# A change to a kernel

A Trainium2 kernel in raw Bass. Each change is traced through the code before it is run; then its result is given, and at the end why.

## The inputs

From the reference program:

~~~python
kernel_name = 'mk_gnn_resnorm_d4_gnn_r8_202e2d'
~~~

The reference program's inputs, by name, type and shape:

~~~text
x: float32 [256, 768]
src: int32 [4096]
dst: int32 [4096]
edge_type_3: int32 [4096]
L0_gnn_query_embs: float32 [8, 64, 768]
L0_gnn_W_rel1: float32 [3, 768, 768]
L0_gnn_W_root1: float32 [768, 768]
L0_gnn_b1: float32 [768]
L0_gnn_W_rel2: float32 [3, 768, 768]
L0_gnn_W_root2: float32 [768, 768]
L0_gnn_b2: float32 [768]
L0_gnn_Wg: float32 [768, 1536]
L0_gnn_bg: float32 [768]
L0_gnn_Wq: float32 [768, 1536]
L0_gnn_bq: float32 [768]
L1_gnn_W1: float32 [768, 768]
L1_gnn_b1: float32 [768]
L1_gnn_W2: float32 [768, 768]
L1_gnn_b2: float32 [768]
L2_gnn_W: float32 [768, 768]
L2_gnn_b: float32 [768]
L3_gnn_W1: float32 [3, 768, 768]
L3_gnn_q1: float32 [768, 4]
L3_gnn_k1: float32 [768, 4]
L3_gnn_b1: float32 [768]
L3_gnn_W2: float32 [3, 768, 768]
L3_gnn_q2: float32 [768, 1]
L3_gnn_k2: float32 [768, 1]
L3_gnn_b2: float32 [768]
~~~

## The kernel

This version passes the check below. Parts that the changes do not touch are left out, as marked.

~~~python
from contextlib import ExitStack
import concourse.bass as bass
from concourse import mybir
P = 128
N = 256
NM = N // P
F = 768
FC = F // P
FH = F // 2
E = 4096
EC = E // P
R = 3
# ... lines 13 to 17 left out
JS = NB // NJ
STEPS = B * JS
HEADS = (4, 1)
BANKS = 8
RAW = 3
RING = FC
HOT = 4
ATT = 4
# ... lines 26 to 40 left out
WEIGHTS = ["WgT_q"]
GATE_AT = []
# ... lines 43 to 49 left out
BY_POOL = [WEIGHTS.index(_n) for _n in ("WgT_q", "W1_1", "W2_0")]
# ... lines 51 to 93 left out
def build(nc, a, out):
    ctx = ExitStack()
    with ctx:
        def sem(name):
            return ctx.enter_context(nc.semaphore(name))
        def sb(name, shape, dt=F32, stack=ctx):
            return stack.enter_context(nc.sbuf_tensor(name, shape, dt))
        raw = sb("weight_raw", [P, RAW, F])
        Wr = sb("weight_split", [P, RING, 2, F], F32R)
        HA = sb("colsA", [P, 2, FC, N], F32R)
        HB = sb("colsB", [P, 2, FC, N], F32R)
        QX = sb("qi_cols", [P, 2, FC, N], F32R)
        TY = sb("y_rows", [P, NM, F])
        Hf = sb("h_cols", [P, FC, N])
        Acnt = sb("edge_counts", [P, NM, R, N])
        AnT = sb("mean_weights_T", [P, 2, NM, R, N], F32R)
        AgT = sb("gcn_weights_T", [P, 2, NM, N], F32R)
        ident = sb("ident", [P, P])
        sel = sb("gate_select", [P, JS, P], F32R)
# ... lines 113 to 119 stand in the diff
        idxf = sb("edge_floats", [P, 3, EC])
        comb = sb("edge_rel_src", [P, EC])
        cnt = sb("counts", [P, NM, 8])
        stat = sb("bn_stats", [P, NM, 2, 6])
        mv = sb("mean_var", [P, NM, 4])
        smx = sb("softmax_small", [P, NM, 4, HEADS[0]])
        epsc = sb("eps", [P, 1])
        scratch = sb("scratch", [P, 1])
        with ExitStack() as stage:
            Mt = sb("gate_moving", [P, B, 2, F], F32R, stage)
# ... lines 130 to 146 left out
        with ExitStack() as stage:
            sb("moving_stays_1", [P, B, 2, F], F32R, stage)
            Y = sb("products", [P, 2, NM, R, F], F32R, stage)
        with ExitStack() as stage:
            U = sb("edge_scores", [P, NM, HEADS[0], R, N], F32, stage)
# ... lines 152 to 156 left out
        with ExitStack() as stage:
            Yg = sb("gcn_products", [P, 2, 2, NM, F], F32R, stage)
# ... lines 159 to 163 left out
        alpha = att[:, 0, :, :].rearrange("p h f -> p (h f)").rearrange("p (c n) -> p c n", c=FC)
        thT = att[:, 1, :, :].rearrange("p h f -> p (h f)").rearrange("p (c n) -> p c n", c=FC)
        wq_rows = [TY[:, 0, :], TY[:, 1, :], att[:, 0, 1, :]]
# ... lines 167 to 175 left out
        def psum(name, width, parts=P):
            return ps[0:parts, NUMBER[name] % BANKS, 0:width]
        tile_full = sem("tile_full")
        drained = {"A": sem("drained_by_act"), "V": sem("drained_by_dve")}
        raw_in = [sem(f"raw_in{s}") for s in range(RAW)]
        high_made = sem("high_made")
        low_by_pool = sem("low_by_pool")
        low_by_dve = sem("low_by_dve")
        chunks_used = sem("chunks_used")
# ... lines 185 to 215 left out
        qk_split = sem("qk_split")
# ... lines 217 to 223 left out
        var_ready = sem("var_ready")
# ... lines 225 to 238 left out
        def wait_drained(eng, *names):
            most = {}
            for name in names:
                e = "A" if KIND[name] == "A" else "V"
                most[e] = max(most.get(e, 0), DRAINS[name])
            for e, n in most.items():
                eng.wait_ge(drained[e], n)
        def wait_split(eng, n):
            i = (n - 1) // FC
            same = sum((k in BY_POOL) == (i in BY_POOL) for k in range(i))
            eng.wait_ge(low_by_pool if i in BY_POOL else low_by_dve, same * FC + (n - 1) % FC + 1)
        def wait_full(eng, name):
            eng.wait_ge(tile_full, NUMBER[name] + 1)
        def place_hg(queue, m):
            for q in range(B // NM):
                b = m * (B // NM) + q
                for part in range(2):
                    rows = hg[q * NB:(q + 1) * NB, part, m, :].bitcast(F32)
                    queue.dma_start(Mt[(2 + part) * LH:(3 + part) * LH, b, :, :].bitcast(F32),
                                    rows.unsqueeze(1).broadcast_to([NB, 2, F])).then_inc(hg_in[b], 16)
        @block.sync
        def _(sp):
# ... lines 261 to 263 left out
            def load_until(i, chunk=0):
                while loaded[0] < min(i * FC + chunk, len(WEIGHTS) * FC):
                    j = loaded[0]
                    if j >= RAW:
                        wait_split(sp, j - RAW + 1)
                    w = a[WEIGHTS[j // FC]].rearrange("(c p) n -> p c n", p=P)
                    sp.dma_start(raw[:, j % RAW, :], w[:, j % FC, :]).then_inc(raw_in[j % RAW], 16)
                    loaded[0] += 1
# ... lines 272 to 277 left out
            for k in range(2):
                sp.dma_start(qk[k][:, :, :], a[f"qk{k}"]).then_inc(small_in, 16)
# ... lines 280 to 285 left out
            for g in range(2):
                load_until(GATE_AT[g] - 1, RAW)
# ... lines 288 to 290 left out
                load_until(GATE_AT[g], RAW)
                for m in range(NM):
                    wait_drained(sp, ("hg", g, m, 1))
                    place_hg(sp, m)
                load_until(GATE_AT[g], 2 * RAW)
                with sp.Fori(1, B // 2) as i2:
                    for u in range(2):
                        sp.wait_ge(prod_ready, i2 * (4 * JS) + (4 + 2 * (STEPS * g + JS * (u - 1))))
                        place_q(g, i2 * 2 + u, u)
            load_until(GATE_AT[1] + 3, RAW)
            sp.wait_ge(gate_added, FC + 1)
            sp.dma_start(xrows[:, :, :], a["x"].rearrange("(m p) f -> p m f", p=P)).then_inc(x_rows_in, 16)
            for k in range(2):
                sp.dma_start(brow[:, k, :], a[f"brow{k}"].partition_broadcast(P)).then_inc(brow_in, 16)
            load_until(WEIGHTS.index("gcn3"))
            sp.wait_ge(xplus_ready, 1)
            sp.dma_start(brow[:, 0, :], a["brow2"].partition_broadcast(P)).then_inc(brow_in, 16)
            load_until(WEIGHTS.index("W1_0"), RAW)
            sp.wait_ge(xplus_ready, 2)
            sp.dma_start(brow[:, 1, :], a["brow3"].partition_broadcast(P)).then_inc(bias1_in, 16)
            load_until(len(WEIGHTS))
# ... lines 312 to 316 left out
        def _(pool):
            pool.iota(iota_i[:, :], [[1, F]], base=0, channel_multiplier=0).then_inc(iota_made, 1)
            pool.memset(ident[:, :], 0.0).then_inc(const_made, 1)
# ... lines 320 to 331 left out
            for k in range(2):
                c = slice(3 * k, 3 * k + 3)
                pool.tensor_tensor(qT[1][:, c, :], q_raw[:, c, :], qT[0][:, c, :], ALU.subtract).then_inc(q_split, 1)
                pool.wait_ge(q_split, k + 1)
            def split_weight(i):
                for c in range(FC):
                    j = i * FC + c
                    pool.wait_ge(high_made, j + 1)
                    pool.tensor_tensor(Wr[:, c, 1, :], raw[:, j % RAW, :], Wr[:, c, 0, :], ALU.subtract).then_inc(
                        low_by_pool, 1)
                    wait_split(pool, j + 1)
            split_weight(BY_POOL[0])
            pool.wait_ge(bg_high, 1)
            pool.tensor_tensor(bg[:, 1, :], bg_raw[:, :], bg[:, 0, :], ALU.subtract).then_inc(bg_split, 1)
            pool.wait_ge(bg_split, 1)
            pool.wait_ge(x_high, 1)
            pool.tensor_tensor(HB[:, 1, :, :], x_raw[:, :, :], HB[:, 0, :, :], ALU.subtract).then_inc(x_split, 1)
            wait_drained(pool, ("qg", 3, 1))
            wait_full(pool, ("AgT", 1))
# ... lines 351 to 358 left out
            for g in range(2):
# ... lines 360 to 364 left out
                with pool.Fori(0, STEPS // ATT) as i:
                    for k in range(ATT):
                        pool.wait_ge(prod_ready, i * (2 * ATT) + (4 + 2 * (STEPS * g + k + 1)))
                        pool.tensor_tensor(att[:, k, 0, :], att[:, k, 0, :], att[:, k, 1, :], ALU.add).then_inc(
                            halves_added, 1)
                pool.wait_ge(tanh_ready, FC * (g + 1))
                pool.tensor_tensor(thT, thT, Hf[:, :, :], ALU.subtract).then_inc(th_ready, 1)
                for c in range(FC):
                    pool.wait_ge(gate_scaled, FC * g + c + 1)
                    pool.tensor_tensor(alpha[:, c, :], alpha[:, c, :], Hf[:, c, :], ALU.add).then_inc(gate_added, 1)
            for k in range(3):
                pool.wait_ge(x_ready, 2 * NM * (k + 1))
                pool.wait_ge(brow_in, 16 * (2 if k < 2 else 3))
                for m in range(NM):
                    ins = pool.tensor_tensor(xplus[:, m, :], xrows[:, m, :], brow[:, k % 2, :], ALU.add)
                ins.then_inc(xplus_ready, 1)
# ... lines 381 to 384 left out
        def _(pe):
            weight = [0]
            def product(out, x, y, start, stop):
                pe.matmul(out, x[0], y[0], start=start, stop=False, skip_group_check=True)
                pe.matmul(out, x[0], y[1], start=False, stop=False, skip_group_check=True)
                return pe.matmul(out, x[1], y[0], start=False, stop=stop, skip_group_check=True)
            def parts(t, *at):
                return [t[(slice(None), part) + at] for part in range(2)]
            def acquire(name):
# ... lines 394 to 424 stand in the diff
            def four(*name):
                return [name + (m, h) for m in range(NM) for h in range(2)]
            def six(*name):
                return [name + (c,) for c in range(FC)]
            def after(what):
# ... lines 430 to 437 stand in the diff
                wait_drained(pe, ("wq", k, R - 1, 0), ("wq", k, R - 1, 1))
# ... lines 439 to 446 stand in the diff
                for s in range(NM):
                    for r in range(R):
                        acquire(("AnT", s, r))
                        for m in range(NM):
                            mm = pe.transpose(psum(("AnT", s, r), N)[:, m * P:(m + 1) * P],
                                              AnS[:, m, r, s * P:(s + 1) * P], ident[:, :])
                        mm.then_inc(tile_full, 1)
                pe.wait_ge(graph_ready, 2)
                for s in range(NM):
                    acquire(("AgT", s))
                    for m in range(NM):
                        mm = pe.transpose(psum(("AgT", s), N)[:, m * P:(m + 1) * P],
                                          AgS[:, m, s * P:(s + 1) * P], ident[:, :])
                    mm.then_inc(tile_full, 1)
            def edge_chunk(c, u, first, last):
                pe.wait_ge(hot_ready, c + 1)
                for m in range(NM):
                    for h in range(2):
                        mm = pe.matmul(psum(("A", m, h), FH), hot[u][:, F + m * P:F + (m + 1) * P],
                                       hot[u][:, h * FH:(h + 1) * FH], start=first, stop=last,
                                       skip_group_check=True)
                mm.then_inc(hot_used, 1)
# ... lines 469 to 476 left out
            pe.drain().then_inc(tile_full, 4)
# ... lines 478 to 481 left out
            for t in qg_tiles:
                acquire(t)
                for part in range(2):
                    pe.matmul(psum(t, FH), ones[:, :], bg[:, part, t[-1] * FH:(t[-1] + 1) * FH], start=(part == 0),
                              stop=False, skip_group_check=True)
# ... lines 487 to 493 stand in the diff
                        qk_rows(g, r)
                    if g == 0 and r == 0:
                        graph_transposes()
                    rows_product(f"Wrel{g + 1}_{r}", four("Y", g, r), of(HB), after("gate0") if g == 1 and r == 0 else None)
                cols_product(f"Wroot{g + 1}", six("agg", g), HB, last=False)
                wait_drained(pe, ("Y", g, R - 1, NM - 1, 1))
                for t in six("agg", g):
                    f = slice(t[-1] * P, (t[-1] + 1) * P)
                    for n in range(R * NM):
                        r, s = n // NM, n % NM
                        mm = product(psum(t, N), parts(Y, s, r, f), parts(AnT, s, r), False, n == R * NM - 1)
                    mm.then_inc(tile_full, 1)
# ... lines 506 to 508 left out
                def gate_sum(i, k):
                    if k % JS == 0:
                        pe.wait_ge(hg_placed, i * (B // NM) + (B * g + k // JS + 1))
                    for n in range(3):
                        if n < 2:
                            pe.wait_ge(prod_ready, i * STEPS + (2 * (STEPS * g + k) + 1 + n))
                        mm = pe.matmul(gsum[k % 2][:, n * 512:(n + 1) * 512], sel[:, k % JS, :],
                                       Mt_graph[:, bass.ds(i * (B // NM) + k // JS, 1), n * 512:(n + 1) * 512],
                                       start=True, stop=True)
                        if n != 1:
                            mm.then_inc(sum_ready, 1)
                def gate_reduce(k, added):
                    pe.wait_ge(halves_added, added)
                    z = P - NJ - k * NJ
                    for h in range(2):
                        mm = pe.matmul(gqi[h], window[:, z:z + P], att[:, k % ATT, 0, h * FH:(h + 1) * FH],
                                       start=(k == 0), stop=(k == STEPS // NM - 1), skip_group_check=True)
                    mm.then_inc(prods_summed, 1)
                wait_drained(pe, ("wq", g, R - 1, 0), ("wqk", g))
# ... lines 528 to 540 left out
                for c in range(FC):
                    acquire(("qiT", g, c))
                    for m in range(NM):
                        mm = pe.transpose(psum(("qiT", g, c), N)[:, m * P:(m + 1) * P],
# ... lines 545 to 551 stand in the diff
                    acquire(("out", 0, m, h))
                    for c in range(3):
                        mm = pe.transpose(psum(("out", 0, m, h), FH)[:, c * P:(c + 1) * P],
                                          alpha[:, 3 * h + c, m * P:(m + 1) * P], ident[:, :])
                    mm.then_inc(tile_full, 1)
            def to_cols(tiles, rows, ready):
                for m in range(NM):
                    for t in tiles:
                        c = t[-1]
                        if m == 0:
                            acquire(t)
                        if c % (FC // 2) == 0:
                            ready(m, c // (FC // 2))
                        mm = pe.transpose(psum(t, N)[:, m * P:(m + 1) * P], rows[:, m, c * P:(c + 1) * P], ident[:, :])
                        if m == NM - 1:
                            mm.then_inc(tile_full, 1)
            def x_to_cols(k):
                to_cols(six("xT", k), xrows, lambda m, h: pe.wait_ge(x_ready, 2 * (NM * k + m) + h + 1))
# ... lines 570 to 588 stand in the diff
                    if s == 0:
                        acquire(t)
                    wait_drained(pe, ("Yg", 0, s, c // (FC // 2)))
                    mm = product(psum(t, N), parts(Yg, 0, s, slice(c * P, (c + 1) * P)), parts(AgT, s),
# ... lines 593 to 602 stand in the diff
                H, C = HEADS[k], 2 * HEADS[k]
                x = (HB, HA)[k]
                acquire(("KT", k))
                for c in range(FC):
                    wait_drained(pe, ("hT", c) if k else ("xT", 2, c))
                    mm = product(psum(("KT", k), N, R * C), parts(wqk[k], c), parts(x, c), c == 0, c == FC - 1)
                mm.then_inc(tile_full, 1)
                wait_drained(pe, ("KT", k))
                acquire(("QN", k))
                for m in range(NM):
                    mm = pe.transpose(psum(("QN", k), 512)[:, m * R * C:(m + 1) * R * C],
                                      KT[0:R * C, m * P:(m + 1) * P], ident[0:R * C, 0:R * C])
                mm.then_inc(tile_full, 1)
                for i in range((H * R + 1) // 2):
                    acquire(("Kb", k, i))
                    for e in range(2 * i, min(2 * i + 2, H * R)):
                        col = (e % R) * C + H + e // R
                        mm = pe.matmul(psum(("Kb", k, i), 512)[:, (e % 2) * N:(e % 2 + 1) * N],
                                       ident[0:R * C, col:col + 1].broadcast_to([R * C, P]), KT[0:R * C, :],
                                       start=True, stop=True)
                    mm.then_inc(tile_full, 1)
                for r in range(R):
                    rows_product(f"W{k + 1}_{r}", four("Yr", k, r), of(x))
                for m in range(NM):
                    for h in range(H):
                        pe.wait_ge(p_ready, k * NM * HEADS[0] + m * H + h + 1)
                        for s in range(NM):
                            name = ("PT", k, m, h, s)
                            acquire(name)
                            for r in range(R):
                                mm = pe.transpose(psum(name, FH)[:, r * P:(r + 1) * P],
                                                  U[:, m, h, r, s * P:(s + 1) * P], ident[:, :])
                            mm.then_inc(tile_full, 1)
                wait_drained(pe, ("PT", k, NM - 1, H - 1, 0), ("PT", k, NM - 1, H - 1, 1),
                             ("Yr", k, R - 1, NM - 1, 1))
                for m in range(NM):
                    for h in range(2):
                        name = ("att", m, h) if k == 0 else ("out", 3, m, h)
                        acquire(name)
                        D = F // H if k == 0 else FH
                        for e in range(FH // D):
                            head = (2 * h + e) if k == 0 else 0
                            f0 = h * FH + e * D
                            for n in range(R * NM):
                                mm = pe.matmul(psum(name, FH)[:, e * D:(e + 1) * D],
# ... lines 648 to 650 left out
                        mm.then_inc(tile_full, 1)
                if k == 0:
                    to_cols([("hT", c) for c in range(FC)], yrows,
                            lambda m, h: pe.wait_ge(elu_rows, m + 1) if h == 0 else None)
        @block.scalar
        def _(act):
# ... lines 657 to 674 stand in the diff
                wait_full(act, name)
                act.activation(dst, src, ACT.Copy).then_inc(tile_high, 1)
            def four(*name):
                return [name + (m, h) for m in range(NM) for h in range(2)]
            act.wait_ge(q_in, 16)
# ... lines 680 to 686 stand in the diff
            act.activation(HB[:, 0, :, :], x_raw[:, :, :], ACT.Copy).then_inc(x_high, 1)
            for m in range(NM):
# ... lines 689 to 724 stand in the diff
                warm(ACT.Sigmoid)
                def sigmoids(first, end):
                    with act.Fori(first // 2, end // 2) as i:
# ... lines 728 to 732 left out
                def drain_qi(m):
                    act.wait_ge(prods_summed, REDS * g + LAG + STEPS // NM * (m + 1))
                    for h in range(2):
                        ins = act.activation(yrows[:, m, h * FH:(h + 1) * FH], gqi[h], ACT.Copy)
                    ins.then_inc(qi_rows, 1)
# ... lines 738 to 740 left out
                sigmoids(half, STEPS)
                drain_qi(1)
                for c in range(FC):
# ... lines 744 to 752 stand in the diff
                                   bias=bcol[:, 2, c:c + 1]).then_inc(drained["A"], 1)
            def layer_norm_std(k):
                warm(ACT.Sqrt)
                for m in range(NM):
                    act.wait_ge(var_ready, NM * k + m + 1)
                    act.activation(mv[:, m, 2:3], mv[:, m, 1:2], ACT.Sqrt, bias=epsc[:, :]).then_inc(std_ready, 1)
            def drain_x(k):
# ... lines 760 to 766 stand in the diff
            layer_norm_std(0)
            drain_x(0)
            drain_gcn(0, 0)
# ... lines 770 to 779 left out
            for k in range(2):
                H, C = HEADS[k], 2 * HEADS[k]
                drain_copy(("KT", k), KT[0:R * C, :], psum(("KT", k), N, R * C))
                drain_copy(("QN", k), QN[:, :, 0:R * C], psum(("QN", k), NM * R * C).rearrange("p (m c) -> p m c", m=NM))
                wait_drained(act, ("QN", k))
                for i in range((H * R + 1) // 2):
                    wait_full(act, ("Kb", k, i))
                    for e in range(2 * i, min(2 * i + 2, H * R)):
                        h, r = e // R, e % R
                        ins = act.activation(U[:, 0, h, r, :], psum(("Kb", k, i), 512)[:, (e % 2) * N:(e % 2 + 1) * N],
                                             ACT.Identity, bias=QN[:, 0, r * C + h:r * C + h + 1])
                    ins.then_inc(u_ready, 1)
                warm(ACT.Exp)
                def exps(m):
                    act.wait_ge(nmax_ready, NM * k + m + 1)
                    for h in range(H):
# ... lines 796 to 802 stand in the diff
                    for m in range(NM):
                        for h in range(2):
                            drain_copy(("Yr", k, r, m, h), Yf[:, m, r, h * FH:(h + 1) * FH], psum(("Yr", k, r, m, h), FH))
                for m in range(NM):
                    for h in range(H):
                        drain_copy(("PT", k, m, h, 0), PT[:, 0, h, :, m * P:(m + 1) * P],
                                   psum(("PT", k, m, h, 0), FH).rearrange("p (r n) -> p r n", r=R))
                if k == 0:
# ... lines 811 to 813 left out
                    for c in range(FC):
                        split_high(("hT", c), HA[:, 0, c, :], psum(("hT", c), N))
            layer_norm_std(3)
        @block.vector
        def _(dve):
            links = [0]
            def link(ins):
                links[0] += 1
                ins.then_inc(dve_chain, 1)
                dve.wait_ge(dve_chain, links[0])
# ... lines 824 to 842 stand in the diff
            def four(*name):
                return [name + (m, h) for m in range(NM) for h in range(2)]
            def half(t):
                return slice(t[-1] * FH, (t[-1] + 1) * FH)
            def split_cols(t, c, src):
                link(dve.tensor_copy(t[:, 0, c, :], src))
                dve.tensor_tensor(t[:, 1, c, :], src, t[:, 0, c, :], ALU.subtract).then_inc(cols_out, 1)
# ... lines 850 to 873 left out
            for part in range(2):
# ... lines 875 to 878 left out
                dve.tensor_copy(sel[p0:p0 + LH, :, :].rearrange("p j (n l) -> p (j n) l", n=NJ),
                                ident[p0:p0 + LH, p0:p0 + LH].unsqueeze(2).broadcast_to([LH, NB, LH])).then_inc(
                    sel_made, 1)
            for m in range(NM):
                drain_copy(("A", m, 1), Acnt[:, m, :, :].rearrange("p r n -> p (r n)")[:, FH:F], psum(("A", m, 1), FH))
# ... lines 884 to 886 left out
            dve.tensor_scalar(cnt[:, :, 3:4], cnt[:, :, 3:4], 1.0, None, ALU.add).then_inc(deg_ready, 1)
            link(dve.tensor_scalar(cnt[:, :, 4:7], cnt[:, :, 0:R], 1.0, None, ALU.max))
            link(dve.reciprocal(cnt[:, :, 4:7], cnt[:, :, 4:7]))
            for m in range(NM):
                for r in range(R):
                    ins = dve.tensor_scalar(AnS[:, m, r, :], Acnt[:, m, r, :], cnt[:, m, 4 + r:5 + r], None, ALU.mult)
            ins.then_inc(graph_ready, 1)
            link(dve.tensor_tensor(AgS[:, :, :], Acnt[:, :, 0, :], Acnt[:, :, 1, :], ALU.add))
            link(dve.tensor_tensor(AgS[:, :, :], AgS[:, :, :], Acnt[:, :, 2, :], ALU.add))
            for m in range(NM):
                d = AgS[:, m, m * P:(m + 1) * P]
                link(dve.tensor_tensor(d, d, ident[:, :], ALU.add))
            dve.wait_ge(root_ready, 1)
            link(dve.reciprocal(cnt[:, :, 7], cnt[:, :, 7]))
            for m in range(NM):
                ins = dve.tensor_scalar(AgS[:, m, :], AgS[:, m, :], cnt[:, m, 7:8], None, ALU.mult)
# ... lines 903 to 923 stand in the diff
                            for k in range(R):
                                split_low(("AnT", s, k), AnT[:, 1, s, k, :], psum(("AnT", s, k), N), AnT[:, 0, s, k, :])
                        for s in range(NM):
                            wait_full(dve, ("AgT", s))
                            v = psum(("AgT", s), N)
# ... lines 929 to 943 stand in the diff
                with dve.Fori(0, B // 2) as i2:
                    for k in range(2 * JS):
                        u = k // JS
# ... lines 947 to 949 left out
                        for n in range(2):
                            dve.wait_ge(sig_ready, i2 * (4 * JS) + (2 * (STEPS * g + k) + n + 1))
                            dve.tensor_tensor(att_flat[k % ATT][:, CHUNKS[n]], gsum[k % 2][:, CHUNKS[n]],
# ... lines 953 to 961 stand in the diff
                    dve.tensor_tensor(alpha[:, c, :], alpha[:, c, :], thT[:, c, :], ALU.mult).then_inc(gate_scaled, 1)
                if g == 0:
# ... lines 964 to 980 stand in the diff
                    for h in range(2):
                        f = slice(h * FH, (h + 1) * FH)
                        dve.tensor_scalar(xrows[:, m, f], yrows[:, m, f], mv[:, m, 0:1], mv[:, m, 3:4], ALU.subtract,
                                          ALU.mult).then_inc(x_ready, 1)
            def y_half(m, h):
                return yrows[:, m, h * FH:(h + 1) * FH]
            def drain_x(k):
# ... lines 988 to 994 stand in the diff
                x = xrows if k == 0 else xplus
                normalise(k, [t for t, _ in TILES if t[:2] == ("out", k)], lambda m, h, tile: dve.tensor_tensor(
                    y_half(m, h), tile, x[:, m, h * FH:(h + 1) * FH], ALU.add))
# ... lines 998 to 1007 left out
            drain_gcn(2, 0)
            dve.wait_ge(xplus_ready, 2)
            residual(2)
# ... lines 1011 to 1017 stand in the diff
                    dve.wait_ge(u_ready, k * ((HEADS[0] * R + 1) // 2) + i + 1)
                    for e in range(2 * i, min(2 * i + 2, H * R)):
                        h, r = e // R, e % R
                        ins = dve.tensor_scalar(U[:, 1, h, r, :], psum(("Kb", k, i), 512)[:, (e % 2) * N:(e % 2 + 1) * N],
                                                QN[:, 1, r * C + h:r * C + h + 1], None, ALU.add)
                    ins.then_inc(drained["V"], 1)
                wait_drained(dve, ("Kb", k, kb - 1))
                for m in range(NM):
                    v = U[:, m, 0:H, :, :].rearrange("p h r n -> p (h r n)")
                    link(dve.scalar_tensor_tensor(out=v, in0=v, scalar=SLOPE, in1=v, op0=ALU.mult, op1=ALU.max))
                    for h in range(H):
                        v = U[:, m, h, :, :].rearrange("p r n -> p (r n)")
                        ins = dve.tensor_tensor_reduce(v, v, hide[:, m, :, :].rearrange("p r n -> p (r n)"), 1.0,
# ... lines 1031 to 1033 left out
                for m in range(NM):
                    for h in range(H):
                        dve.wait_ge(e_ready, k * NM * HEADS[0] + m * H + h + 1)
                        v = U[:, m, h, :, :].rearrange("p r n -> p (r n)")
                        ins = dve.tensor_tensor_reduce(v, v, Acnt[:, m, :, :].rearrange("p r n -> p (r n)"), 1.0,
                                                       0.0, ALU.mult, ALU.add, smx[:, m, 2, h:h + 1])
                        ins.then_inc(p_ready, 1)
                    dve.wait_ge(p_ready, k * NM * HEADS[0] + (m + 1) * H)
# ... lines 1042 to 1048 stand in the diff
                                   psum(("PT", k, m, h, 1), FH).rearrange("p (r n) -> p r n", r=R))
                if k == 0:
                    D = F // H
                    dve.wait_ge(bias1_in, 16)
                    for m in range(NM):
                        for h in range(2):
                            wait_full(dve, ("att", m, h))
                            for e in range(2):
                                head = 2 * h + e
                                f = slice(head * D, (head + 1) * D)
                                ins = dve.scalar_tensor_tensor(out=yrows[:, m, f],
# ... lines 1060 to 1062 left out
                            ins.then_inc(drained["V"], 1)
# ... lines 1064 to 1068 left out
                        dve.tensor_tensor(t, t, elu_m[:, m, :], ALU.add).then_inc(elu_rows, 1)
# ... lines 1070 to 1076 left out
def kernel(**inputs):
# ... lines 1078 to 1081 left out
    def cols(w):
        return np.ascontiguousarray(np.transpose(w))
    def chunks(v):
# ... lines 1085 to 1113 left out
~~~

## The check

Each version is built for the chip and then run in the instruction-level simulator with its race detector on. The run must end, and the outputs must be finite and agree with the reference within bounds. A version can fail by a data race, a semaphore race, a deadlock, NaN or inf, wrong values, a read of memory that it has not written, or a refusal by the build. The simulator fills memory that was never written with NaN and refuses most reads of bytes that still belong to an earlier tile.

## Change 1, to the kernel above

~~~diff
--- before.py
+++ after.py
@@ -113,7 +113,8 @@
         window = sb("ones_window", [P, 2 * P])
         bcol = sb("bias_cols", [P, 4, FC])
         qk = [sb(f"qk{k}", [P, FC, 2 * HEADS[k]]) for k in range(2)]
-        qks = [sb(f"qk_split{k}", [P, 2, FC, 2 * HEADS[k]], F32R) for k in range(2)]
+        qks = [sb(f"qk_split{k}", [P, FC, 2, 2 * HEADS[k]], F32R) for k in range(2)]
+        fold = [sb(f"fold{k}", [4 * HEADS[k], 2 * HEADS[k]]) for k in range(2)]
         wqk = [sb(f"wqk{k}", [P, 2, FC, R * 2 * HEADS[k]], F32R) for k in range(2)]
         QN = sb("q_of_node", [P, NM, R * 2 * HEADS[0]])
         KT = window[0:R * 2 * HEADS[0], :]
@@ -394,31 +395,36 @@
                 i = NUMBER[name]
                 if i >= BANKS:
                     wait_drained(pe, TILES[i - BANKS][0])
-            def stream(name, tiles, operands, ready=None, first=True, last=True):
+            def stream(name, groups, operands, ready=None, first=True, last=True):
                 i = weight[0]
                 assert WEIGHTS[i] == name, (WEIGHTS[i], name)
                 weight[0] += 1
-                for c in range(FC):
-                    if ready is not None:
-                        ready(c)
-                    wait_split(pe, FC * i + c + 1)
-                    for n, (tile, out) in enumerate(tiles):
-                        if c == 0 and first:
-                            acquire(tile)
-                        x, y = operands(tile, c, [Wr[:, c, 0, :], Wr[:, c, 1, :]])
-                        mm = product(out, x, y, first and c == 0, last and c == FC - 1)
-                        if last and c == FC - 1:
-                            mm.then_inc(tile_full, 1)
-                        elif n == len(tiles) - 1:
+                for n, group in enumerate(groups):
+                    for c in range(FC):
+                        if n == 0:
+                            if ready is not None:
+                                ready(c)
+                            wait_split(pe, FC * i + c + 1)
+                        for tile, out in group:
+                            if c == 0 and first:
+                                acquire(tile)
+                            x, y = operands(tile, c, [Wr[:, c, 0, :], Wr[:, c, 1, :]])
+                            mm = product(out, x, y, first and c == 0, last and c == FC - 1)
+                            if last and c == FC - 1:
+                                mm.then_inc(tile_full, 1)
+                        if n == len(groups) - 1 and not (last and c == FC - 1):
                             mm.then_inc(chunks_used, 1)
                 if last:
                     pe.drain().then_inc(chunks_used, 1)
-            def rows_product(name, tiles, cols, ready=None, first=True):
-                stream(name, [(t, psum(t, FH)) for t in tiles],
+            def rows_product(name, tiles, cols, ready=None, first=True, by_rows=False):
+                tiles = [(t, psum(t, FH)) for t in tiles]
+                groups = [tiles[:2], tiles[2:]] if by_rows else [tiles]
+                stream(name, groups,
                        lambda t, c, w: (cols(c, t[-2]), [p[:, t[-1] * FH:(t[-1] + 1) * FH] for p in w]), ready,
                        first)
-            def cols_product(name, tiles, x, ready=None, first=True, last=True):
-                stream(name, [(t, psum(t, N)) for t in tiles],
+            def cols_product(name, tiles, x, ready=None, first=True, last=True, by_tile=False):
+                tiles = [(t, psum(t, N)) for t in tiles]
+                stream(name, [[t] for t in tiles] if by_tile else [tiles],
                        lambda t, c, w: ([p[:, t[-1] * P:(t[-1] + 1) * P] for p in w], parts(x, c)), ready, first, last)
             def of(t):
                 return lambda c, m: parts(t, c, slice(m * P, (m + 1) * P))
@@ -430,8 +436,24 @@
                 return lambda c: pe.wait_ge(cols_out, AFTER[what] + c + 1)
             def qk_rows(k, r):
                 C = 2 * HEADS[k]
-                stream(f"W{k + 1}T_{r}", [(("wq", k, r, h), psum(("wq", k, r, h), FH, C)) for h in range(2)],
-                       lambda t, c, w: (parts(qks[k], c), [p[:, t[-1] * FH:(t[-1] + 1) * FH] for p in w]))
+                i = weight[0]
+                assert WEIGHTS[i] == f"W{k + 1}T_{r}"
+                weight[0] += 1
+                for c in range(FC):
+                    wait_split(pe, FC * i + c + 1)
+                    for h in range(2):
+                        t, f = ("wq", k, r, h), slice(h * FH, (h + 1) * FH)
+                        if c == 0:
+                            acquire(t)
+                        pe.matmul(psum(t, FH, 2 * C), qks[k][:, c, :, :].rearrange("p a c -> p (a c)"),
+                                  Wr[:, c, 0, f], start=(c == 0), stop=False, skip_group_check=True)
+                        mm = pe.matmul(psum(t, FH, C), qks[k][:, c, 0, :], Wr[:, c, 1, f],
+                                       start=False, stop=(c == FC - 1), skip_group_check=True)
+                        if c == FC - 1:
+                            mm.then_inc(tile_full, 1)
+                    if c < FC - 1:
+                        mm.then_inc(chunks_used, 1)
+                pe.drain().then_inc(chunks_used, 1)
             def qk_transposes(k):
                 C = 2 * HEADS[k]
                 acquire(("wqk", k))
@@ -439,8 +461,8 @@
                 for r in range(R):
                     for c in range(FC):
                         o = c * R * C + r * C
-                        mm = pe.transpose(psum(("wqk", k), 512)[:, o:o + C], wq_rows[r][0:C, c * P:(c + 1) * P],
-                                          ident[0:C, 0:C])
+                        mm = pe.matmul(psum(("wqk", k), 512)[:, o:o + C], wq_rows[r][0:2 * C, c * P:(c + 1) * P],
+                                       fold[k][:, :], start=True, stop=True)
                 mm.then_inc(tile_full, 1)
             def graph_transposes():
                 pe.wait_ge(graph_ready, 1)
@@ -487,7 +509,7 @@
             rows_product("WgT_q", qg_tiles, lambda c, m: [qT[part][:, c, m * P:(m + 1) * P] for part in range(2)],
                          first=False)
             pe.wait_ge(x_split, 1)
-            pe.wait_ge(qk_split, 2)
+            pe.wait_ge(qk_split, 4)
             for g in range(2):
                 for r in range(R):
                     if r < R - 1:
@@ -545,7 +567,8 @@
                                           yrows[:, m, c * P:(c + 1) * P], ident[:, :])
                     mm.then_inc(tile_full, 1)
                 cols_product("WqT_h", six("alpha", g), HA, last=False)
-                cols_product("WqT_q", six("alpha", g), QX, lambda c: wait_drained(pe, ("qiT", g, c)), first=False)
+                cols_product("WqT_q", six("alpha", g), QX, lambda c: wait_drained(pe, ("qiT", g, c)), first=False,
+                             by_tile=(g == 1))
             for h in range(2):
                 pe.wait_ge(gate_added, FC + (h + 1) * (FC // 2))
                 for m in range(NM):
@@ -570,19 +593,20 @@
             def x_chunk(k):
                 return lambda c: wait_drained(pe, ("xT", k, c))
             def gcn_rows(k, n, slot):
-                for s in range(NM):
-                    for t in four("out", k):
-                        m, h = t[-2:]
-                        if s == 0:
-                            acquire(t)
-                        if m == 0:
-                            wait_drained(pe, ("Yg", n, s, h))
-                        mm = product(psum(t, FH), parts(AgT, s, slice(m * P, (m + 1) * P)),
-                                     parts(Yg, slot, s, slice(h * FH, (h + 1) * FH)), s == 0, s == NM - 1)
-                        if s == NM - 1:
-                            mm.then_inc(tile_full, 1)
+                for m in range(NM):
+                    for s in range(NM):
+                        for h in range(2):
+                            t = ("out", k, m, h)
+                            if s == 0:
+                                acquire(t)
+                            if m == 0:
+                                wait_drained(pe, ("Yg", n, s, h))
+                            mm = product(psum(t, FH), parts(AgT, s, slice(m * P, (m + 1) * P)),
+                                         parts(Yg, slot, s, slice(h * FH, (h + 1) * FH)), s == 0, s == NM - 1)
+                            if s == NM - 1:
+                                mm.then_inc(tile_full, 1)
             x_to_cols(0)
-            rows_product("gcn1", four("Yg", 0), of(HB), x_chunk(0))
+            rows_product("gcn1", four("Yg", 0), of(HB), x_chunk(0), by_rows=True)
             for s in range(NM):
                 for t in six("agg", 2):
                     c = t[-1]
@@ -593,10 +617,10 @@
                                  s == 0, s == NM - 1)
                     if s == NM - 1:
                         mm.then_inc(tile_full, 1)
-            rows_product("gcn2", four("Yg", 1), of(HA), after("gcn"))
+            rows_product("gcn2", four("Yg", 1), of(HA), after("gcn"), by_rows=True)
             gcn_rows(1, 1, 1)
             x_to_cols(1)
-            rows_product("gcn3", four("Yg", 2), of(HB), x_chunk(1))
+            rows_product("gcn3", four("Yg", 2), of(HB), x_chunk(1), by_rows=True)
             gcn_rows(2, 2, 0)
             x_to_cols(2)
             for k in range(2):
@@ -657,18 +681,17 @@
             def drain_copy(name, dst, src):
                 wait_full(act, name)
                 act.activation(dst, src, ACT.Copy).then_inc(drained["A"], 1)
-            split = [0]
-            def split_weight(chunks=range(FC)):
-                i = split[0]
-                split[0] += FC - 1 in chunks
-                if i >= len(WEIGHTS):
-                    return
-                for c in chunks:
-                    j = i * FC + c
+            split = [0, 0]
+            def split_to(i, chunk=0):
+                for j in range(split[0], min(i * FC + chunk, len(WEIGHTS) * FC)):
                     act.wait_ge(raw_in[j % RAW], 16 * (j // RAW + 1))
-                    if i > 0:
+                    if j >= RING:
                         act.wait_ge(chunks_used, j - RING + 1)
-                    act.activation(Wr[:, c, 0, :], raw[:, j % RAW, :], ACT.Copy).then_inc(high_made, 1)
+                    act.activation(Wr[:, j % RING, 0, :], raw[:, j % RAW, :], ACT.Copy).then_inc(high_made, 1)
+                    split[0] = j + 1
+            def split_ahead(chunk=FC - 1):
+                split[1] += 1
+                split_to(split[1], chunk)
             def warm(function):
                 act.activation(scratch[:, :], epsc[:, :], function)
             def split_high(name, dst, src):
@@ -680,7 +703,7 @@
             for k in range(2):
                 c = slice(3 * k, 3 * k + 3)
                 act.activation(qT[0][:, c, :], q_raw[:, c, :], ACT.Copy).then_inc(q_high, 1)
-            split_weight()
+            split_to(1)
             act.wait_ge(small_in, 16 * 4)
             act.activation(bg[:, 0, :], bg_raw[:, :], ACT.Copy).then_inc(bg_high, 1)
             act.wait_ge(x_in, 16)
@@ -689,36 +712,36 @@
                 drain_copy(("A", m, 0), Acnt[:, m, :, :].rearrange("p r n -> p (r n)")[:, 0:FH], psum(("A", m, 0), FH))
             act.wait_ge(deg_ready, 1)
             act.activation(cnt[:, :, 7], cnt[:, :, 3], ACT.Sqrt).then_inc(root_ready, 1)
-            split_weight()
+            split_ahead()
             for c in range(4):
                 for h in range(2):
                     split_high(("qg", c, h), qg[:, 0, c, h * FH:(h + 1) * FH], psum(("qg", c, h), FH))
             for g in range(2):
                 def drain_qk(r):
-                    drain_copy(("wq", g, r, 0), wq_rows[r][0:2 * HEADS[g], 0:FH], psum(("wq", g, r, 0), FH, 2 * HEADS[g]))
+                    drain_copy(("wq", g, r, 0), wq_rows[r][0:4 * HEADS[g], 0:FH], psum(("wq", g, r, 0), FH, 4 * HEADS[g]))
                 for r in range(R):
                     if r < R - 1:
-                        split_weight()
+                        split_ahead()
                         drain_qk(r)
                     if g == 0 and r == 0:
                         for s in range(NM):
                             for k in range(R):
                                 split_high(("AnT", s, k), AnT[:, 0, s, k, :], psum(("AnT", s, k), N))
                         act.wait_ge(qg_placed, 16 * 8)
-                    split_weight()
+                    split_ahead()
                     for t in four("Y", g, r):
                         split_high(t, Y[:, 0, t[-2], r, t[-1] * FH:(t[-1] + 1) * FH], psum(t, FH))
                 if g == 0:
                     act.wait_ge(small_in, 16 * 4)
-                split_weight()
+                split_ahead()
                 for c in range(FC):
                     wait_full(act, ("agg", g, c))
                     act.activation(Hf[:, c, :], psum(("agg", g, c), N), ACT.Relu,
                                    bias=bcol[:, g, c:c + 1]).then_inc(drained["A"], 1)
-                split_weight()
+                split_ahead()
                 for t in four("hg", g):
                     split_high(t, hg[:, 0, t[-2], t[-1] * FH:(t[-1] + 1) * FH], psum(t, FH))
-                split_weight(range(RAW))
+                split_to(GATE_AT[g], RAW)
                 drain_qk(R - 1)
                 split_high(("wqk", g), wqk[g][:, 0, :, :].rearrange("p c n -> p (c n)"),
                            psum(("wqk", g), FC * R * 2 * HEADS[g]))
@@ -744,9 +767,9 @@
                     wait_full(act, ("qiT", g, c))
                     act.activation(thT[:, c, :], psum(("qiT", g, c), N), ACT.Tanh).then_inc(tanh_ready, 1)
                     split_high(("qiT", g, c), QX[:, 0, c, :], psum(("qiT", g, c), N))
-                split_weight(range(RAW, FC))
-                split_weight()
-                split_weight()
+                split_ahead(FC)
+                split_ahead()
+                split_ahead()
                 for c in range(FC):
                     wait_full(act, ("alpha", g, c))
                     act.activation(alpha[:, c, :], psum(("alpha", g, c), N), ACT.Sigmoid,
@@ -760,7 +783,7 @@
                 for c in range(FC):
                     split_high(("xT", k, c), HB[:, 0, c, :], psum(("xT", k, c), N))
             def drain_gcn(k, slot):
-                split_weight()
+                split_ahead()
                 for t in four("Yg", k):
                     split_high(t, Yg[:, 0, slot, t[-2], t[-1] * FH:(t[-1] + 1) * FH], psum(t, FH))
             act.wait_ge(const_made, 9)
@@ -796,7 +819,7 @@
                         v = U[:, m, h, :, :].rearrange("p r n -> p (r n)")
                         act.activation(v, v, ACT.Exp, bias=smx[:, m, 1, h:h + 1]).then_inc(e_ready, 1)
                 for r in range(R):
-                    split_weight()
+                    split_ahead()
                     if r == 0:
                         for m in range(NM):
                             exps(m)
@@ -824,19 +847,17 @@
             def drain_copy(name, dst, src):
                 wait_full(dve, name)
                 dve.tensor_copy(dst, src).then_inc(drained["V"], 1)
-            split = [1]
-            def split_chunk(i, c):
-                j = i * FC + c
-                dve.wait_ge(high_made, j + 1)
-                dve.tensor_tensor(Wr[:, c, 1, :], raw[:, j % RAW, :], Wr[:, c, 0, :],
-                                  ALU.subtract).then_inc(low_by_dve, 1)
-            def split_weight(chunks=range(FC)):
-                i = split[0]
-                split[0] += FC - 1 in chunks
-                if i >= len(WEIGHTS) or i in BY_POOL:
-                    return
-                for c in chunks:
-                    split_chunk(i, c)
+            split = [0, 0]
+            def split_to(i, chunk=0):
+                for j in range(split[0], min(i * FC + chunk, len(WEIGHTS) * FC)):
+                    if j // FC not in BY_POOL:
+                        dve.wait_ge(high_made, j + 1)
+                        dve.tensor_tensor(Wr[:, j % RING, 1, :], raw[:, j % RAW, :], Wr[:, j % RING, 0, :],
+                                          ALU.subtract).then_inc(low_by_dve, 1)
+                    split[0] = j + 1
+            def split_ahead(chunk=FC - 1):
+                split[1] += 1
+                split_to(split[1], chunk)
             def split_low(name, dst, src, high):
                 dve.wait_ge(tile_high, HIGHS[name])
                 dve.tensor_tensor(dst, src, high, ALU.subtract).then_inc(drained["V"], 1)
@@ -903,21 +924,24 @@
             ins.then_inc(graph_ready, 1)
             dve.wait_ge(small_in, 16 * 4)
             for k in range(2):
-                link(dve.tensor_copy(qks[k][:, 0, :, :], qk[k][:, :, :]))
-                dve.tensor_tensor(qks[k][:, 1, :, :], qk[k][:, :, :], qks[k][:, 0, :, :], ALU.subtract).then_inc(
+                C = 2 * HEADS[k]
+                link(dve.tensor_copy(qks[k][:, :, 0, :], qk[k][:, :, :]))
+                dve.tensor_tensor(qks[k][:, :, 1, :], qk[k][:, :, :], qks[k][:, :, 0, :], ALU.subtract).then_inc(
                     qk_split, 1)
-            split_weight()
+                dve.tensor_tensor(fold[k][:, :], ident[0:2 * C, 0:C], ident[0:2 * C, C:2 * C], ALU.add).then_inc(
+                    qk_split, 1)
+            split_ahead()
             for c in range(4):
                 for h in range(2):
                     f = slice(h * FH, (h + 1) * FH)
                     split_low(("qg", c, h), qg[:, 1, c, f], psum(("qg", c, h), FH), qg[:, 0, c, f])
             for g in range(2):
                 def drain_qk(r):
-                    drain_copy(("wq", g, r, 1), wq_rows[r][0:2 * HEADS[g], FH:F], psum(("wq", g, r, 1), FH, 2 * HEADS[g]))
+                    drain_copy(("wq", g, r, 1), wq_rows[r][0:4 * HEADS[g], FH:F], psum(("wq", g, r, 1), FH, 4 * HEADS[g]))
                 for r in range(R):
                     if r < R - 1:
                         if (g, r) != (1, 0):
-                            split_weight()
+                            split_ahead()
                         drain_qk(r)
                     if g == 0 and r == 0:
                         for s in range(NM):
@@ -929,15 +953,15 @@
                             link(dve.tensor_scalar(AgT[:, 0, s, :], v, cnt[:, s, 7:8], None, ALU.mult))
                             dve.scalar_tensor_tensor(out=AgT[:, 1, s, :], in0=v, scalar=cnt[:, s, 7:8], in1=AgT[:, 0, s, :],
                                                      op0=ALU.mult, op1=ALU.subtract).then_inc(drained["V"], 1)
-                    split_weight()
+                    split_ahead()
                     for t in four("Y", g, r):
                         split_low(t, Y[:, 1, t[-2], r, half(t)], psum(t, FH), Y[:, 0, t[-2], r, half(t)])
-                split_weight()
+                split_ahead()
                 split_relu(g)
-                split_weight()
+                split_ahead()
                 for t in four("hg", g):
                     split_low(t, hg[:, 1, t[-2], half(t)], psum(t, FH), hg[:, 0, t[-2], half(t)])
-                split_weight(range(RAW))
+                split_to(GATE_AT[g], RAW)
                 drain_qk(R - 1)
                 v = [wqk[g][:, part, :, :].rearrange("p c n -> p (c n)") for part in range(2)]
                 split_low(("wqk", g), v[1], psum(("wqk", g), FC * R * 2 * HEADS[g]), v[0])
@@ -953,9 +977,9 @@
                                               qrep_flat[u][:, CHUNKS[n]], ALU.mult).then_inc(prod_ready, 1)
                 for c in range(FC):
                     split_low(("qiT", g, c), QX[:, 1, c, :], psum(("qiT", g, c), N), QX[:, 0, c, :])
-                split_weight(range(RAW, FC))
-                split_weight()
-                split_weight()
+                split_ahead(FC)
+                split_ahead()
+                split_ahead()
                 dve.wait_ge(th_ready, g + 1)
                 for c in range(FC):
                     wait_drained(dve, ("alpha", g, c))
@@ -964,17 +988,23 @@
                     for c in range(FC):
                         dve.wait_ge(gate_added, c + 1)
                         split_cols(HB, c, alpha[:, c, :])
-                        split_chunk(split[0], c)
-                    split[0] += 1
+                        split_to(split[1] + 1, min(c + 1, FC - 1))
+                    split[1] += 1
             def normalise(k, tiles, add):
-                for t in tiles:
+                def statistics(t):
+                    m, h = t[-2:]
+                    wait_drained(dve, t)
+                    ins = dve.bn_stats(stat[:, m, h, :], y_half(m, h))
+                    if h == 1:
+                        link(ins)
+                        dve.bn_aggr(mv[:, m, 0:2], stat[:, m, :, :]).then_inc(var_ready, 1)
+                for n, t in enumerate(tiles):
                     m, h = t[-2:]
                     wait_full(dve, t)
                     add(m, h, psum(t, FH)).then_inc(drained["V"], 1)
-                    wait_drained(dve, t)
-                    link(dve.bn_stats(stat[:, m, h, :], y_half(m, h)))
-                    if h == 1:
-                        dve.bn_aggr(mv[:, m, 0:2], stat[:, m, :, :]).then_inc(var_ready, 1)
+                    if n > 0:
+                        statistics(tiles[n - 1])
+                statistics(tiles[-1])
                 for m in range(NM):
                     dve.wait_ge(std_ready, NM * k + m + 1)
                     link(dve.reciprocal(mv[:, m, 3:4], mv[:, m, 2:3]))
@@ -988,7 +1018,7 @@
                 for c in range(FC):
                     split_low(("xT", k, c), HB[:, 1, c, :], psum(("xT", k, c), N), HB[:, 0, c, :])
             def drain_gcn(k, slot):
-                split_weight()
+                split_ahead()
                 for t in four("Yg", k):
                     split_low(t, Yg[:, 1, slot, t[-2], half(t)], psum(t, FH), Yg[:, 0, slot, t[-2], half(t)])
             def residual(k):
@@ -1011,7 +1041,7 @@
             drain_x(2)
             for k in range(2):
                 H, C = HEADS[k], 2 * HEADS[k]
-                split_weight()
+                split_ahead()
                 wait_drained(dve, ("QN", k))
                 kb = (H * R + 1) // 2
                 for i in range(kb):
@@ -1042,7 +1072,7 @@
                     link(dve.tensor_scalar(smx[:, m, 3, 0:H], smx[:, m, 2, 0:H], EPS_Z, None, ALU.add))
                     link(dve.reciprocal(smx[:, m, 3, 0:H], smx[:, m, 3, 0:H]))
                 for _ in range(2):
-                    split_weight()
+                    split_ahead()
                 for m in range(NM):
                     for h in range(H):
                         drain_copy(("PT", k, m, h, 1), PT[:, 1, h, :, m * P:(m + 1) * P],
~~~

### Trace

**Step 1. Hunks, in order.**
- `qks` becomes [P, FC, 2, 2H]. `fold0`/`fold1` (16×8, 4×2 fp32) are new.
- `stream` loops groups, then chunks. `rows_product` gains `by_rows`, `cols_product` gains `by_tile`.
- `qk_rows` is written out: a 2C-column stationary plus a C-column one, in the wq banks.
- `qk_transposes` uses matmuls with `fold`. The `qk_split` wait goes from 2 to 4.
- `WqT_q` goes by tile at g=1. `gcn_rows` runs m outside s. gcn1 to gcn3 use `by_rows`.
- ACT: `split_weight` becomes `split_to`/`split_ahead`, default FC-1 chunks (raw, Wr, `high_made`, `chunks_used`).
- DVE: the same with `low_by_dve`; `fold` is made; `drain_qk` takes 4H rows; the gate-0 loop uses `split_to`; `normalise` delays the statistics by one tile.
- The SP block is not altered.

**Step 2. Folding.** For k=0, C=8. `qks[k][:, c, :, :]` flattens to 16 contiguous columns, so PSUM rows 0:8 hold q_hi·w_hi and rows 8:16 hold q_lo·w_hi. The second matmul, with start=False, adds q_hi·w_lo on rows 0:8. Both stay in quadrant 0, and the only start is at c=0 in each bank, so the bits are set and it accumulates. The fold matmul has K=16 and rhs `ident[0:16,0:8] + ident[0:16,8:16]`, which gives row i plus row i+8. That equals the old three-term product. Each start=True there clears bits, not data, and its columns are disjoint. The values are right.

**Step 3. Is `fold` written before it is read?** DVE increments `qk_split` twice per k, 4 in all, and PE does `pe.wait_ge(qk_split, 4)` before the g loop. `ident` was already read by DVE for `sel`. The drains copy 4H rows, exactly the rows read. `fold` adds 40 bytes per partition; the total cannot be formed.

**Step 4. `stream` counts.** One group, last=True: chunks 0..4 increment `chunks_used`, and the drain supplies the sixth. last=False: six increments. `by_rows`: group 0 (m=0) waits for all six chunks, group 1 rereads them and increments. Wr has six slots, so nothing is overwritten before its increment. Tiles fill m0h0, m0h1, m1h0, m1h1, matching the `four` order. Each total is six per weight.

**Step 5. `gcn_rows`.** With m=0 the loop passes s=0,1 and h=0,1, and each waits for its Yg tile, so m=1 needs no further wait. The four banks fill in NUMBER order. No fault.

**Step 6. `normalise`.** For n=0..3 the adds run, and the statistics of tile n-1 follow. `statistics(tiles[-1])` closes the last. `link` on h=1, with in-order increments, follows the h=0 `bn_stats` on the same engine. `var_ready` is still 2 per call. `bn_aggr` for m=0 now comes after the add of the next tile in the order, which needs nothing that ACT does behind its `var_ready` wait. Closed.

**Step 7. Lag of the splits.** `split_ahead` number n stops at n·6+5, so chunk 5 of weight n is split only by the following call. Question: does anything between call n and call n+1 need that chunk? First trips: call 1 gives w1 chunks 0..4, and the qg drains need only w0. Call 2 begins with w1 chunk 5, and `drain_qk(0)` then needs w1. Call 3 begins with w2 chunk 5, ahead of the Y drains. Seven and eight follow with agg and hg. The old code split three chunks of w9 at the place of `split_to(GATE_AT[g], RAW)`, so GATE_AT[0] is 9 by this count; the definition is left out. That call begins with w8 chunk 5, ahead of `drain_qk(R - 1)`. PE's own order holds.

**Step 8. Gate 0 on DVE.** split[1] is 11. At c=0, `split_to(12, 1)` does w11 chunk 5, then w12 chunk 0; c=4 and c=5 stop at w12 chunk 4. `drain_qk(0)` at g=1 needs w11, complete. The next call starts with w12 chunk 5, before the Y drains. No cycle.

**Step 9. Second gate, and SP.** By the same count g=1 calls 12..18, so GATE_AT[1] = 19. Then `split_ahead(FC)` completes w19, the next does w20 chunks 0..4, and the next w20 chunk 5 plus w21 chunks 0..4 (j=126..130). w19 and w20 are WqT_h and WqT_q, so w21 is gcn1. Chunk j=131 is left unsplit on both engines.

SP after the gates runs `load_until(GATE_AT[1] + 3, RAW)`, that is up to j = 22·6+3 = 135, exclusive. At j=134 it runs `wait_split(sp, j - RAW + 1)` with n=132: i = 131//6 = 21, chunk 5. gcn1 is not in BY_POOL, so this is a `low_by_dve` wait for j=131. For j=133 the chunk is 130, already split, so SP stops exactly at 134.

**Step 10. Who splits j=131?** DVE needs `high_made` ≥ 132 for it. ACT makes that in its next `split_ahead`, which stands in `drain_gcn(0, 0)`. Printed before it on ACT are `layer_norm_std(0)` and `drain_x(0)`. `layer_norm_std(0)` waits for `var_ready` 1 and 2, which come from DVE's `normalise(0, ...)`. Its adds read `x = xrows if k == 0 else xplus`. `xrows` is filled by SP's `sp.dma_start(xrows[:, :, :], a["x"]...)`, which stands after the blocked `load_until`.

DVE's wait on `x_rows_in` lies in left-out lines. The DMA increments it, and without such a wait the earlier version would have raced. The cycle: SP waits for the low part of j=131; that waits for ACT's high part; ACT waits for `var_ready`; DVE waits for x; SP has not issued x. Before the change gcn1 was split entirely in the gate tail, so SP could go through.

**Step 11. Could another path break it?** The pool splits only BY_POOL weights. The gate-0 loop is under `if g == 0`. The issue of x is not duplicated in printed lines. Raw holds three chunks and SP is one in-order stream. Nothing printed opens the cycle.

**Step 12. Weighing.** Folding, grouping, `gcn_rows` and the statistics hold. The cycle over gcn1's last chunk does not depend on timing, and it is met before any output is written. It rests on the count that makes GATE_AT[1] = 19 and on the hidden x wait, both fixed by the passing code's pattern. The forecast is a deadlock.

Verdict before the run: it deadlocks (chance of passing: 4 in 100).

### Result

The version deadlocked.

~~~text
DeadlockException: Deadlock detected!
simulate(): machine quiescent with 19 timeline(s) still parked — deadlock:
  core 0 I-4108: parked on SemWait { wait: SyncWait { sync_type: semaphore, id: 158, ant_name: Some("x_ready"), wait_mode: sem_ge_imm, wait_value: Some(1), wait_reg: None }, receive_overhead_ns: 29 }
  core 0 I-451: parked on SemWait { wait: SyncWait { sync_type: semaphore, id: 108, ant_name: Some("low_by_dve"), wait_mode: sem_ge_imm, wait_value: Some(126), wait_reg: None }, receive_overhead_ns: 0 }
  core 0 I-6055: parked on SemWait { wait: SyncWait { sync_type: semaphore, id: 156, ant_name: Some("var_ready"), wait_mode: sem_ge_imm, wait_value: Some(1), wait_reg: None }, receive_overhead_ns: 8 }
[cut]
~~~

## Trying a fix

Steps 9 and 10 found this. The `low_by_dve` wait at 126 is SP's for chunk 131 (20·6+6); `x_ready` at 1 is PE's in `x_to_cols(0)`, `var_ready` at 1 ACT's. The message is cut. SP's load ahead must stop at chunk 133, before `xrows`.

~~~diff
--- before.py
+++ after.py
@@ -299,5 +299,5 @@
                         sp.wait_ge(prod_ready, i2 * (4 * JS) + (4 + 2 * (STEPS * g + JS * (u - 1))))
                         place_q(g, i2 * 2 + u, u)
-            load_until(GATE_AT[1] + 3, RAW)
+            load_until(GATE_AT[1] + 3, RAW - 1)
             sp.wait_ge(gate_added, FC + 1)
             sp.dma_start(xrows[:, :, :], a["x"].rearrange("(m p) f -> p m f", p=P)).then_inc(x_rows_in, 16)
~~~

Chunk 133 needs only chunk 130 split, which the gate tail does, so SP reaches x and both brow loads. Chunk 131 is already in `raw`, and chunk 134 follows under `load_until(WEIGHTS.index("gcn3"))`. The later loads depend on splits in `drain_gcn` and, for the last weights, on those of the attention part and of the pool, which need no transfer behind them. Counts and space stay the same. The risk is a fault in the GCN or attention part that the deadlock hid; recounting the splits there shows no cycle. Chance of passing: 86 in 100.

The patched version passed the check.

The patched version passed, so the cycle is gone and no second fault showed; it was not run on a chip. The patch cures the fault and keeps the whole change. It gives up no load, since chunk 134 could not start before chunk 131 was split. The cause's "must stop at chunk 133" is too strong: by the code, splitting chunk 131 in the gate tail on ACT and DVE would also free SP.

## Why change 1 failed

The rule comes from the code: each engine's stream waits in order, so a wait deadlocks when the increment it needs stands behind work that needs a later instruction of the waiting stream. Before the change, both ACT and DVE split all six chunks of gcn1 in the gate tail, ahead of the first use of `xrows`, and that protected SP's longer prefetch. A chip would hang too.

The trace in hindsight. The forecast was right, and steps 9 and 10 decided it. Steps 7 and 9 took `GATE_AT` as 9 and 19 by counting calls, since its definition is left out; the wait value in the message fits gcn1 at index 21 with one Pool-split weight before it. Step 10's DVE wait on `x_rows_in` stands in left-out lines and is still unprinted. The patch only moves chunk 134 behind the x and brow loads, and its pass fits that link without showing which of those loads was waited for. The folding, `by_rows` grouping, `gcn_rows` order and delayed statistics stay in the patched version, which passed; that supports steps 2 to 6 for the simulator. The trace named no second fault, and the run showed none.

To carry over. When a change delays part of a split or release to a later call, take each in-order queue that waits for that part and check that nothing it issues afterwards is needed before that later call; compute the exact chunk at which its prefetch stops.
